# A change to a kernel

A Trainium2 kernel in Tile for eight cores. Each change is traced through the code before it is run; then its result is given, and at the end why.

## The inputs

From the reference program:

~~~python
kernel_name = 'mk_seq_preln_d1_jaxref_r8_0c5eb3'
~~~

The reference program's inputs, by name, type and shape, before any split over the cores:

~~~text
L0_attn_x: bfloat16 [32, 256, 128]
L0_attn_Wq: bfloat16 [128, 128]
L0_attn_Wk: bfloat16 [128, 128]
L0_attn_Wv: bfloat16 [128, 128]
L0_attn_Wo: bfloat16 [128, 128]
L0_ffn_gate_kernel: bfloat16 [128, 16]
L0_ffn_gate_bias: bfloat16 [16]
L0_ffn_w_gate: bfloat16 [16, 128, 64]
L0_ffn_w_up: bfloat16 [16, 128, 64]
L0_ffn_w_down: bfloat16 [16, 64, 128]
L0_ffn_sw_gate: bfloat16 [128, 128]
L0_ffn_sw_up: bfloat16 [128, 128]
L0_ffn_sw_down: bfloat16 [128, 128]
~~~

## The kernel

This version passes the check below.

~~~python
import ml_dtypes
import numpy as np
import concourse.bass as bass
import concourse.tile as tile
from concourse import mybir
from concourse.libnrt import PhysicalAddress, get_dma_mask_from_physical, logical_to_physical_core_id
from concourse.kernels.custom_comms.operand import DstId, remote_transfer
BF = mybir.dt.bfloat16
FH = mybir.dt.float16
F32 = mybir.dt.float32
ALU = mybir.AluOpType
ACTF = mybir.ActivationFunctionType
AX = mybir.AxisListType
DVE_HEADS = 5
ENG = mybir.EngineType
LIMIT = 16383.5
CORES = ("core_a", "core_b", "hbm")
def input_shard_spec():
    return {"L0_attn_x": (CORES, None, None)}
def _tables():
    ident = np.eye(128, dtype=np.float32)
    p = np.arange(128)[:, None] % 64
    up = (np.arange(128)[:, None] >= 64)
    i = np.arange(64)[None, :]
    own = (i >= p).astype(np.float32)
    nxt = (p > i).astype(np.float32)
    m0 = np.concatenate([np.where(up, nxt, own), np.where(up, own, nxt)], 1)
    m1 = np.concatenate([np.where(up, 0.0, own), np.where(up, own, nxt)], 1)
    heads = (((np.arange(128)[:, None] // 8) % 4) == np.arange(4)[None, :]).astype(np.float32)
    tie = np.broadcast_to(np.arange(16) * -1.2e-7, (128, 16)).astype(np.float32)
    j = np.arange(256)[None, :] - 128 - np.arange(128)[:, None]
    win = np.where((j <= 0) & (j > -64), 0.0, -1e30).astype(np.float32)
    return win, (np.concatenate([ident, m0, m1], 1).astype(ml_dtypes.bfloat16), ident.astype(np.float16),
            np.concatenate([heads, tie], 1).astype(np.float32))
def kernel(tc, ins, outs):
    nc = tc.nc
    out = outs[0]
    x = ins["L0_attn_x"]
    win, (tb_b, tb_h, tb_f) = _tables()
    table_b = nc.inline_tensor(tb_b, "table_b")
    table_h = nc.inline_tensor(tb_h, "table_h")
    table_f = nc.inline_tensor(tb_f, "table_f")
    table_s = nc.inline_tensor(win, "table_s")
    pk = (np.arange(64)[:, None, None, None] == (8 * np.arange(4)[:, None] + 4 * (np.arange(128)[None, :] >= 64))[None, None] + np.arange(4)[:, None, None])
    table_p = nc.inline_tensor(pk.astype(ml_dtypes.bfloat16), "table_p")
    comb_dram = nc.dram_tensor("comb_dram", [2, 16, 512], BF)
    from contextlib import ExitStack
    with ExitStack() as es:
        const = es.enter_context(tc.sbuf_pool(name="const", bufs=1))
        work = es.enter_context(tc.sbuf_pool(name="work", bufs=2))
        big = es.enter_context(tc.psum_pool(name="big", bufs=2))
        acc = es.enter_context(tc.psum_pool(name="acc", bufs=1))
        tr = acc
        nc.scalar.preload_act_table_set("natural_log_exp_and_others")
        xs = const.tile([128, 8, 128], BF, name="xs")
        xv = x[:, :, :].rearrange("b (p k) c -> p b k c", k=2)
        xb = xs[:].rearrange("p (b k) c -> p b k c", k=2)
        wn = const.tile([128, 4, 128], BF, name="wn")
        cb_t = const.tile([128, 384], BF, name="cb_t")
        idh = const.tile([128, 128], FH, name="idh")
        cf = const.tile([128, 20], F32, name="cf")
        W = {nm: ins["L0_attn_W" + nm][:, :] for nm in "qkvo"}
        nc.sync.dma_start(out=xb[:, 0], in_=xv[:, 0])
        nc.scalar.dma_start(out=cb_t[:], in_=table_b[:, :])
        nc.gpsimd.dma_start(out=idh[:], in_=table_h[:, :])
        nc.sync.dma_start(out=wn[:, 0, :], in_=W["q"])
        nc.scalar.dma_start(out=wn[:, 1, :], in_=W["k"])
        nc.gpsimd.dma_start(out=xb[:, 2], in_=xv[:, 2])
        nc.sync.dma_start(out=xb[:, 1], in_=xv[:, 1])
        nc.scalar.dma_start(out=wn[:, 2, :], in_=W["v"])
        nc.gpsimd.dma_start(out=xb[:, 3], in_=xv[:, 3])
        nc.sync.dma_start(out=cf[:], in_=table_f[:, :])
        nc.sync.dma_start(out=wn[:, 3, :], in_=W["o"])
        gk = const.tile([128, 16], BF, name="gk")
        nc.sync.dma_start(out=gk[:], in_=ins["L0_ffn_gate_kernel"][:, :])
        gb = const.tile([128, 16], BF, name="gb")
        nc.sync.dma_start(out=gb[:], in_=ins["L0_ffn_gate_bias"][:].partition_broadcast(128))
        wg = const.tile([128, 9, 128], BF, name="wg")
        wu = const.tile([128, 9, 128], BF, name="wu")
        wd = const.tile([128, 9, 128], BF, name="wd")
        for w, a, bnm in ((wg, "w_gate", "sw_gate"), (wu, "w_up", "sw_up")):
            nc.sync.dma_start(out=w[:, 0:8, :].rearrange("p a (e m) -> p (a e) m", e=2),
                              in_=ins["L0_ffn_" + a][:, :, :].rearrange("e h m -> h e m"))
            nc.sync.dma_start(out=w[:, 8, :], in_=ins["L0_ffn_" + bnm][:, :])
        nc.sync.dma_start(out=wd[:, 0:8, :], in_=ins["L0_ffn_w_down"][:, :, :].flatten_outer_dims().rearrange("(a p) h -> p a h", p=128))
        nc.sync.dma_start(out=wd[:, 8, :], in_=ins["L0_ffn_sw_down"][:, :])
        pick = const.tile([64, 4, 4, 128], BF, name="pick")
        nc.sync.dma_start(out=pick[:], in_=table_p[:, :, :, :])
        idb = cb_t[:, 0:128]
        msk = cb_t[:, 128:384].rearrange("p (k f) -> p k f", k=2)
        vz = const.tile([128, 4, 2, 16, 9], FH, name="vz")
        vf = const.tile([128, 8, 16, 9], FH, name="vf")
        ones = const.tile([128, 1], BF, name="ones")
        smask = const.tile([128, 256], F32, name="smask")
        zero = const.tile([128, 512], BF, name="zero")
        bias = const.tile([128, 16], F32, name="bias")
        kc = const.tile([128, 4], F32, name="kc")
        nc.vector.memset(kc[:, 0:2], 1e-5)
        nc.vector.memset(kc[:, 2:4], -0.5)
        nc.vector.memset(vf[:, :, :, 8], 1.0)
        nc.vector.memset(zero[:], 0.0)
        nc.gpsimd.memset(ones[:], 1.0)
        nc.gpsimd.memset(vz[0:64, :, 1], 0.0)
        nc.gpsimd.memset(vz[64:128, :, 0], 0.0)
        xn = const.tile([128, 8, 128], FH, name="xn")
        xnT = const.tile([128, 1024], FH, name="xnT")
        kT = const.tile([128, 1024], FH, name="kT")
        qT = const.tile([128, 1024], FH, name="qT")
        qm = const.tile([128, 4, 1024], FH, name="qm")
        wt = const.tile([128, 4, 128], BF, name="wt")
        x1 = const.tile([128, 8, 128], F32, name="x1")
        xn2T = const.tile([128, 8, 128], FH, name="xn2T")
        lg = const.tile([128, 8, 16], F32, name="lg")
        rls = const.tile([128, 4, 2, 16], F32, name="rls")
        mine = const.tile([128, 8, 128], BF, name="mine")
        every = [const.tile([128, 8, 512], BF, name="every%d" % k) for k in range(2)]
        scale = float(1.0 / np.sqrt(8.0))
        st_, mv_, rs_ = {}, {}, {}
        def ln_stats(key, src):
            st = work.tile([128, 2, 6], F32, name="st", bufs=3)
            mv = work.tile([128, 2, 2], F32, name="mv", bufs=3)
            for k in range(2):
                nc.vector.bn_stats(out=st[:, k, :], in_=src[:, k, :])
                nc.vector.bn_aggr(out=mv[:, k, :], in_=st[:, k, :])
            mv_[key] = mv
        def ln_rstd(key, pool=False):
            rs = work.tile([128, 2], F32, name="rs", bufs=3)
            mv = mv_[key]
            if pool:
                nc.gpsimd.tensor_tensor(out=rs[:], in0=mv[:, :, 1], in1=kc[:, 0:2], op=ALU.add)
                hold["pow"] = nc.gpsimd.tensor_tensor(out=rs[:], in0=rs[:], in1=kc[:, 2:4], op=ALU.pow)
            else:
                nc.scalar.activation(out=rs[:], in_=mv[:, :, 1], func=ACTF.Ln, bias=kc[:, 0:1])
                hold.setdefault("exps", []).append(nc.scalar.activation(out=rs[:], in_=rs[:], func=ACTF.Exp, scale=-0.5))
            rs_[key] = rs
        def ln_apply(key, src, dst, eng):
            for k in range(2):
                eng.tensor_scalar(out=dst[:, k, :], in0=src[:, k, :], scalar1=mv_[key][:, k, 0:1], scalar2=rs_[key][:, k:k + 1],
                                  op0=ALU.subtract, op1=ALU.mult)
        def xsb(b):
            return xs[:, 2 * b:2 * b + 2, :]
        def warm(n, dst):
            for _ in range(n):
                nc.tensor.matmul(dst, lhsT=zero[:, 0:128], rhs=zero[:, 0:dst.free_size()], start=False, stop=False, skip_group_check=True)
        hold = {"slow": False}
        def p_stats(b):
            ln_stats(("a", b), xsb(b))
        def p_rstd(b):
            ln_rstd(("a", b))
        def p_apply(b):
            ln_apply(("a", b), xsb(b), xn[:, 2 * b:2 * b + 2, :], nc.vector)
        def p_tr(b):
            xp = tr.tile([128, 2, 128], FH, name="xp", tag="pre")
            for k in range(2):
                nc.tensor.transpose(xp[:, k, :], xn[:, 2 * b + k, :], idh[:])
            hold["xp", b] = xp
        def p_xnT(b):
            sl = slice(256 * b, 256 * b + 256)
            nc.vector.tensor_copy(out=xnT[:, sl].rearrange("c (p k) -> c p k", k=2), in_=hold["xp", b][:].rearrange("c k p -> c p k"))
        def p_qk(b):
            sl = slice(256 * b, 256 * b + 256)
            qk = acc.tile([128, 2, 256], F32, name="qk", tag="pre")
            for k in range(2):
                nc.tensor.matmul(qk[:, k, :], lhsT=wt[:, k, :], rhs=xnT[:, sl], start=True, stop=True)
            hold["qk", b] = qk
        def p_v(b):
            vp = tr.tile([128, 2, 16, 8], F32, name="vp", tag="ffn" if b < 2 else "pre")
            for k in range(2):
                t = 2 * b + k
                nc.tensor.matmul(vp[:, k].rearrange("p h d -> p (h d)"), lhsT=xnT[:, 128 * t:128 * t + 128], rhs=wt[:, 2, :], start=True, stop=True)
            hold["vp", b] = vp
        def p_qT(b):
            nc.scalar.copy(out=qT[:, 256 * b:256 * b + 256], in_=hold["qk", b][:, 0, :])
        def p_kT(b, eng):
            eng(out=kT[:, 256 * b:256 * b + 256], in_=hold["qk", b][:, 1, :])
        def p_vf(b):
            nc.scalar.copy(out=vf[:, 2 * b:2 * b + 2, :, 0:8].rearrange("p t h d -> p (t h) d"), in_=hold["vp", b][:].rearrange("p t h d -> p (t h) d"))
            nc.gpsimd.tensor_copy(out=vz[0:64, b, 0], in_=vf[0:64, 2 * b])
            nc.gpsimd.tensor_copy(out=vz[64:128, b, 1], in_=vf[64:128, 2 * b])
        def p_qm(b):
            sl = slice(256 * b, 256 * b + 256)
            for j in range(4):
                nc.vector.tensor_scalar(out=qm[:, j, sl], in0=qT[:, sl], scalar1=cf[:, j:j + 1], scalar2=None, op0=ALU.mult)
        o_, pt_, s_ = {}, {}, {}
        def score(u):
            t, rr = u // 2, u % 2
            hf = t % 2
            s = big.tile([128, 2, 4, 128], F32, name="s", tag="big")
            s_[u] = s
            with tc.high_priority():
                for r2 in range(2):
                    r = 2 * rr + r2
                    rows = slice(32 * r, 32 * r + 32)
                    nc.tensor.matmul(s[0:64, r2, :, :], lhsT=kT[rows, 128 * t:128 * t + 64],
                                     rhs=qm[rows, :, 128 * t:128 * t + 128], start=True, stop=True, tile_position=(32 * r, 0))
                    lo = 128 * t + (128 if hf == 0 else 64)
                    base = qm[rows, :, lo:lo + 64]
                    rhs = bass.AP(base.tensor, base.offset, [base.ap[0], base.ap[1], [-64 if hf == 0 else 0, 2], base.ap[2]])
                    nc.tensor.matmul(s[64:128, r2, :, :].rearrange("p j (k i) -> p j k i", k=2), lhsT=kT[rows, 128 * t + 64:128 * t + 128],
                                     rhs=rhs, start=True, stop=True, tile_position=(32 * r, 64))
        def expo(u):
            pt = work.tile([128, 8, 128], BF, name="pt", bufs=4)
            pt_[u] = pt
            e = nc.scalar.activation(out=pt[:], in_=s_[u][:].rearrange("p r j c -> p (r j) c"), func=ACTF.Exp, scale=scale)
            if u >= 14:
                hold.setdefault("exps", []).append(e)
        def mask(u):
            pt = pt_[u]
            mk = msk[:, (u // 2) % 2, :].unsqueeze(1)
            for eng, a, n in ((nc.vector, 0, DVE_HEADS), (nc.gpsimd, DVE_HEADS, 8 - DVE_HEADS)):
                if n:
                    eng.tensor_tensor(out=pt[:, a:a + n, :], in0=pt[:, a:a + n, :], in1=mk.to_broadcast([128, n, 128]), op=ALU.mult)
        def values(u):
            t, rr = u // 2, u % 2
            b, hf = t // 2, t % 2
            if u % 4 == 0:
                o = acc.tile([128, 2, 16, 9], F32, name="o", tag="pre" if b == 3 else "o")
                o_[b] = o
                nc.tensor.matmul(o[:].rearrange("p t h d -> p (t h d)"), lhsT=zero[:, 0:128], rhs=zero[:, 0:288], start=True, stop=False, skip_group_check=True)
            o, pt = o_[b], pt_[u]
            for k in range(8):
                h = 8 * rr + k
                if hf == 0:
                    nc.tensor.matmul(o[0:64, :, h, :], lhsT=pt[:, k, 0:64], rhs=vz[:, b, :, h, :], start=False, stop=False, skip_group_check=True)
                    nc.tensor.matmul(o[64:128, 0, h, :], lhsT=pt[:, k, 64:128], rhs=vf[:, t, h, :], start=False, stop=True, skip_group_check=True)
                else:
                    nc.tensor.matmul(o[:, 1, h, :], lhsT=pt[:, k, :], rhs=vf[:, t, h, :], start=False, stop=True, skip_group_check=True)
        def f_norm(b):
            o = o_[b]
            rl = rls[:, b]
            nc.vector.reciprocal(out=rl, in_=o[:, :, :, 8])
            on = work.tile([128, 2, 16, 8], FH, name="on")
            nc.vector.tensor_tensor(out=on[:].rearrange("p t h d -> p (t h) d"), in0=o[:, :, :, 0:8].rearrange("p t h d -> p (t h) d"),
                                    in1=rl.rearrange("p t h -> p (t h)").unsqueeze(2).to_broadcast([128, 32, 8]), op=ALU.mult)
            hold["on", b] = on
        def f_otr(b):
            on = hold["on", b]
            op = tr.tile([128, 2, 128], FH, name="op", tag="wo")
            for k in range(2):
                nc.tensor.transpose(op[:, k, :], on[:, k].rearrange("p h d -> p (h d)"), idh[:])
            hold["op", b] = op
        def f_oT(b):
            oT = work.tile([128, 2, 128], FH, name="oT")
            nc.scalar.copy(out=oT[:], in_=hold["op", b][:])
            hold["oT", b] = oT
        def f_wo(b):
            ap = tr.tile([128, 2, 128], F32, name="ap", tag="wo")
            od = hold["oT", b][:].rearrange("c t p -> c (t p)").rearrange("c (p k) -> c k p", k=2)
            for k in range(2):
                nc.tensor.matmul(ap[:, k, :], lhsT=od[:, k, :], rhs=wt[:, 3, :], start=True, stop=True)
            hold["ap", b] = ap
        def f_x1(b):
            xb1 = x1[:, 2 * b:2 * b + 2, :]
            nc.vector.tensor_tensor(out=xb1, in0=hold["ap", b][:], in1=xsb(b), op=ALU.add)
            ln_stats(("f", b), xb1)
        def f_rstd(b):
            ln_rstd(("f", b), pool=(b >= 2 and not hold["slow"]))
        def f_apply(b):
            xn2 = work.tile([128, 2, 128], FH, name="xn2")
            ln_apply(("f", b), x1[:, 2 * b:2 * b + 2, :], xn2, nc.vector)
            hold["xn2", b] = xn2
        def f_tr(b):
            xp2 = tr.tile([128, 2, 128], FH, name="xp2", tag="wo" if b == 3 else "ffn")
            for k in range(2):
                nc.tensor.transpose(xp2[:, k, :], hold["xn2", b][:, k, :], idh[:])
            hold["xp2", b] = xp2
        def f_xT(b):
            nc.vector.tensor_copy(out=xn2T[:, 2 * b:2 * b + 2, :], in_=hold["xp2", b][:])
        def f_lg(b):
            lp = tr.tile([128, 2, 16], F32, name="lp", tag="wo" if b == 3 else "ffn")
            for k in range(2):
                nc.tensor.matmul(lp[:, k, :], lhsT=xn2T[:, 2 * b + k, :], rhs=gk[:], start=True, stop=True)
            hold["lp", b] = lp
        def f_sig(b):
            lb = lg[:, 2 * b:2 * b + 2, :]
            if b >= 1 or hold["slow"]:
                act = nc.scalar.activation(out=lb, in_=hold["lp", b][:], func=ACTF.Tanh, scale=0.5)
                if not hold["slow"]:
                    follow(act, hold["exps"][-1])
            else:
                e = nc.scalar.activation(out=lb, in_=hold["lp", b][:], func=ACTF.Exp, scale=-1.0)
                hold.setdefault("exps", []).append(e)
        def f_sg2(b):
            lb = lg[:, 2 * b:2 * b + 2, :]
            if b >= 1 or hold["slow"]:
                nc.vector.tensor_scalar(out=lb, in0=lb, scalar1=0.5, scalar2=0.5, op0=ALU.mult, op1=ALU.add)
            else:
                nc.vector.tensor_scalar(out=lb, in0=lb, scalar1=1.0, scalar2=None, op0=ALU.add)
                nc.vector.reciprocal(out=lb, in_=lb)
        cbs = [const.tile([128, 8, 512], BF, name="cb%d" % k) for k in range(2)]
        def router(hb):
            T = 4
            e = lg[:, 4 * hb:4 * hb + 4, :]
            sc = work.tile([128, T, 16], F32, name="sc")
            nc.vector.tensor_tensor(out=sc[:], in0=e, in1=bias[:].unsqueeze(1).to_broadcast([128, T, 16]), op=ALU.add)
            yield
            s2 = sc[:].rearrange("p t (g k) -> p (t g) k", k=2)
            hi = work.tile([128, T * 8], F32, name="hi")
            ps = work.tile([128, T * 8], F32, name="ps")
            nc.vector.tensor_tensor(out=hi[:], in0=s2[:, :, 0], in1=s2[:, :, 1], op=ALU.max)
            yield
            nc.vector.tensor_tensor(out=ps[:], in0=s2[:, :, 0], in1=s2[:, :, 1], op=ALU.add)
            yield
            h2 = hi[:].rearrange("p (g k) -> p g k", k=2)
            p2 = ps[:].rearrange("p (g k) -> p g k", k=2)
            gs = work.tile([128, T * 4], F32, name="gs")
            nc.vector.tensor_tensor(out=gs[:], in0=h2[:, :, 0], in1=h2[:, :, 1], op=ALU.add)
            yield
            nc.vector.tensor_tensor(out=gs[:], in0=gs[:], in1=p2[:, :, 0], op=ALU.max)
            yield
            nc.vector.tensor_tensor(out=gs[:], in0=gs[:], in1=p2[:, :, 1], op=ALU.max)
            yield
            g2 = gs[:].rearrange("p (g k) -> p g k", k=2)
            gh = work.tile([128, T * 2], F32, name="gh")
            gl = work.tile([128, T * 2], F32, name="gl")
            nc.vector.tensor_tensor(out=gh[:], in0=g2[:, :, 0], in1=g2[:, :, 1], op=ALU.max)
            yield
            nc.vector.tensor_tensor(out=gl[:], in0=g2[:, :, 0], in1=g2[:, :, 1], op=ALU.min)
            yield
            gh2 = gh[:].rearrange("p (g k) -> p g k", k=2)
            gl2 = gl[:].rearrange("p (g k) -> p g k", k=2)
            ta = work.tile([128, T], F32, name="ta")
            tb = work.tile([128, T], F32, name="tb")
            nc.vector.tensor_tensor(out=ta[:], in0=gh2[:, :, 0], in1=gh2[:, :, 1], op=ALU.min)
            yield
            nc.vector.tensor_tensor(out=tb[:], in0=gl2[:, :, 0], in1=gl2[:, :, 1], op=ALU.max)
            yield
            nc.vector.tensor_tensor(out=ta[:], in0=ta[:], in1=tb[:], op=ALU.max)
            yield
            gm = work.tile([128, T, 4], F32, name="gm")
            nc.vector.tensor_tensor(out=gm[:], in0=gs[:].rearrange("p (t g) -> p t g", g=4),
                                    in1=ta[:].unsqueeze(2).to_broadcast([128, T, 4]), op=ALU.is_ge)
            yield
            mk = work.tile([128, T, 16], F32, name="mk")
            nc.vector.tensor_tensor(out=mk[:].rearrange("p t (g k) -> p (t g) k", k=4), in0=sc[:].rearrange("p t (g k) -> p (t g) k", k=4),
                                    in1=gm[:].rearrange("p t g -> p (t g)").unsqueeze(2).to_broadcast([128, T * 4, 4]), op=ALU.mult)
            yield
            t8 = work.tile([128, T, 8], F32, name="t8")
            for t in range(T):
                nc.vector.max(out=t8[:, t, :], in_=mk[:, t, :])
            yield
            sm = work.tile([128, T], F32, name="sm")
            nc.vector.tensor_reduce(out=sm[:], in_=t8[:, :, 0:4], axis=AX.X, op=ALU.add)
            yield
            nc.vector.tensor_scalar(out=sm[:], in0=sm[:], scalar1=1e-20, scalar2=None, op0=ALU.add)
            yield
            nc.vector.reciprocal(out=sm[:], in_=sm[:])
            yield
            ge = work.tile([128, T, 16], F32, name="ge")
            nc.vector.tensor_tensor(out=ge[:], in0=mk[:], in1=t8[:, :, 3:4].to_broadcast([128, T, 16]), op=ALU.is_ge)
            yield
            nc.vector.scalar_tensor_tensor(out=ge[:], in0=ge[:], scalar=2.5, in1=mk[:], op0=ALU.mult, op1=ALU.mult)
            yield
            cw = work.tile([128, 16, T], BF, name="cw")
            hold["cw"] = nc.vector.tensor_tensor(out=cw[:].rearrange("p e t -> p t e"), in0=ge[:], in1=sm[:].unsqueeze(2).to_broadcast([128, T, 16]), op=ALU.mult)
            yield
            cp = acc.tile([64, 128], BF, name="cp", tag=("o", "ffn")[hb])
            nc.tensor.transpose(cp[:], cw[:].rearrange("p e t -> p (e t)"), idb)
            cT = cT_[hb]
            nc.vector.tensor_copy(out=cT[:], in_=cp[:])
            yield
            queue = nc.scalar if hold["slow"] else nc.sync
            queue.dma_start(out=comb_dram[hb].rearrange("e (t p) -> (e t) p", p=128), in_=cT[:])
            cb = cbs[hb]
            v = comb_dram[hb].rearrange("(a e) n -> e a n", e=2)
            for a0 in (0, 4)[hb:]:
                for sd in range(2):
                    queue.dma_start(out=cb[64 * sd:64 * sd + 64, a0:a0 + 4, :], in_=v[sd, a0:a0 + 4].unsqueeze(0).to_broadcast([64, 4, 512]))
        cT_ = [const.tile([64, 128], BF, name="cT%d" % k) for k in range(2)]
        cp_ = {}
        def spread(a):
            cbp = acc.tile([128, 4, 128], F32, name="cbp", tag=("wo", "ffn")[order.index(a) % 2])
            cp_[a] = cbp
            for t in range(4):
                nc.tensor.matmul(cbp[:, t, :], lhsT=pick[:, t, a, :], rhs=cT_[1][:], start=True, stop=True)
        gu_, hh_, y_ = {}, {}, {}
        def gate_up(hb, a):
            rhs = xn2T[:, 4 * hb:4 * hb + 4, :].rearrange("p t c -> p (t c)")
            if "gus" in hold:
                gu_[hb, a] = hold["gus"][moe.index((hb, a)) % 2]
            else:
                gu_[hb, a] = big.tile([128, 2, 512], F32, name="gu", tag="big")
            gu = gu_[hb, a]
            nc.tensor.matmul(gu[:, 0, :], lhsT=wg[:, a, :], rhs=rhs, start=True, stop=True)
            nc.tensor.matmul(gu[:, 1, :], lhsT=wu[:, a, :], rhs=rhs, start=True, stop=True)
        def follow(later, *earlier):
            for e in earlier:
                tc.add_manual_dep(later.ins, e.ins.name, mybir.DependencyInfo(mybir.DependencyClass.NoSync, mybir.DependencyReason.DATA))
        def hidden(hb, a):
            gu = gu_[hb, a]
            sg = work.tile([128, 512], BF, name="sg", bufs=6)
            act = nc.scalar.activation(out=sg[:], in_=gu[:, 0, :], func=ACTF.Silu)
            if not hold["slow"]:
                follow(act, *hold["exps"])
            if not hold["slow"] or hb == 0:
                hh_[hb, a] = work.tile([128, 512], BF, name="hh", bufs=20)
            hh = hh_[hb, a]
            if hb == 0 or a not in (4, 7):
                ub = work.tile([128, 512], BF, name="ub", bufs=6)
                nc.scalar.copy(out=ub[:], in_=gu[:, 1, :])
                eng = nc.gpsimd if a in ((3, 0, 2, 5, 4), (8, 3, 2))[hb] and not hold["slow"] else nc.vector
                mul = eng.tensor_tensor(out=hh[:], in0=ub[:], in1=sg[:], op=ALU.mult)
                if eng is nc.gpsimd:
                    follow(mul, hold["pow"])
            else:
                nc.vector.tensor_tensor(out=hh[:], in0=gu[:, 1, :], in1=sg[:], op=ALU.mult)
        def combine(hb, a):
            hh = hh_[hb, a]
            if a < 8:
                if hb == 1 and a < 4:
                    hold["near"] = nc.vector.tensor_tensor(out=hh[:], in0=cp_[a][:].rearrange("p t c -> p (t c)"), in1=hh[:], op=ALU.mult)
                    if order.index(a) < 3:
                        spread(order[order.index(a) + 2])
                    return
                if hb == 1 and a in (5, 4) and not hold["slow"]:
                    nc.gpsimd.tensor_tensor(out=hh[:], in0=hh[:], in1=cbs[hb][:, a, :], op=ALU.mult)
                    return
                mul = nc.vector.tensor_tensor(out=hh[:], in0=hh[:], in1=cbs[hb][:, a, :], op=ALU.mult)
                if hb == 1:
                    follow(mul, hold["near"])
                elif not hold["slow"]:
                    follow(mul, hold["cw"])
        def down(hb, a, first, last):
            if first:
                y = acc.tile([128, 4, 128], F32, name="y", tag=("o", "pre")[hb])
                y_[hb] = y
                nc.tensor.matmul(y[:].rearrange("p t c -> p (t c)"), lhsT=zero[:, 0:128], rhs=zero[:], start=True, stop=False, skip_group_check=True)
            y, hh = y_[hb], hh_[hb, a]
            for t in range(4):
                nc.tensor.matmul(y[:, t, :], lhsT=hh[:, 128 * t:128 * t + 128], rhs=wd[:, a, :], start=False, stop=last, skip_group_check=True)
            if last:
                nc.vector.tensor_tensor(out=mine[:, 4 * hb:4 * hb + 4, :], in0=y[:], in1=x1[:, 4 * hb:4 * hb + 4, :], op=ALU.add)
        cc = es.enter_context(tc.collective(replica_groups=[list(range(8))], shared_outs=[every[0][:], every[1][:]], sems=14))
        ov = out[:, :, :].rearrange("(r h b) (p k) c -> h p r b (k c)", r=8, h=2, k=2)
        def send(hb):
            src = mine[:, 4 * hb:4 * hb + 4, :]
            flat = src.rearrange("p t c -> p (t c)")
            for arm in tc.SwitchCoreId([ENG.Pool, ENG.SP]):
                rank = arm.logical % 8
                root = logical_to_physical_core_id(arm.logical - rank, arm.node_id_4, trn_type="TRN2")
                if rank:
                    pa = PhysicalAddress.from_phys(root)
                    cc.remote_dma_fused([remote_transfer(dst_ids=[DstId(rid=pa.rid, pnc=pa.pnc)],
                                                         dma_engine_mask=get_dma_mask_from_physical(arm.pa.phys, root),
                                                         remote_sem=cc.sems[7 * hb + rank - 1].sem, src=flat, dst=every[hb][:, rank, :])])
                else:
                    cc.wait_entry_barrier(synchronizes=[])
                    nc.sync.dma_start(out=ov[hb, :, 0], in_=src.rearrange("p (b k) c -> p b (k c)", k=2))
                    for r in (1, 2, 4, 5, 3, 6, 7):
                        peer = logical_to_physical_core_id(arm.logical + r, arm.node_id_4, trn_type="TRN2")
                        got = every[hb][:, r, :]
                        cc.wait_inc(cc.sems[7 * hb + r - 1], bin(get_dma_mask_from_physical(peer, arm.pa.phys)).count("1"), acquire=[got])
                        nc.sync.dma_start(out=ov[hb, :, r], in_=got.rearrange("p (b f) -> p b f", b=2))
        def slow_attention(b, sbufs):
            o = acc.tile([128, 2, 16, 9], F32, name="o", tag="o")
            o_[b] = o
            nc.tensor.matmul(o[:].rearrange("p t h d -> p (t h d)"), lhsT=zero[:, 0:128], rhs=zero[:, 0:288], start=True, stop=False, skip_group_check=True)
            for hf in range(2):
                t = 2 * b + hf
                for r in range(4):
                    rows = slice(32 * r, 32 * r + 32)
                    kts = range(1 - hf, 2)
                    k0 = 128 * kts[0]
                    s = sbufs[r % 2][:].rearrange("p a (j k) -> p (a j) k", k=256)
                    for j in range(4):
                        nc.tensor.matmul(s[:, j, k0:256], lhsT=qm[rows, j, 128 * t:128 * t + 128],
                                         rhs=kT[rows, 128 * t - 128 + k0:128 * t + 128], start=True, stop=True, tile_position=(32 * r, 0))
                    sm = work.tile([128, 4, 256], F32, name="slow_s")
                    mx = work.tile([128, 4], F32, name="slow_m")
                    pq = work.tile([128, 4, 256], FH, name="slow_p")
                    n = 256 - k0
                    nc.vector.tensor_scalar(out=sm[:, :, k0:256], in0=s[:, :, k0:256], scalar1=scale, scalar2=None, op0=ALU.mult)
                    nc.vector.tensor_tensor(out=sm[:, :, k0:256], in0=sm[:, :, k0:256], in1=smask[:, k0:256].unsqueeze(1).to_broadcast([128, 4, n]), op=ALU.add)
                    nc.vector.tensor_reduce(out=mx[:], in_=sm[:, :, k0:256], axis=AX.X, op=ALU.max)
                    nc.vector.tensor_tensor(out=sm[:, :, k0:256], in0=sm[:, :, k0:256], in1=mx[:].unsqueeze(2).to_broadcast([128, 4, n]), op=ALU.subtract)
                    nc.scalar.activation(out=pq[:, :, k0:256], in_=sm[:, :, k0:256], func=ACTF.Exp)
                    pp = acc.tile([128, 2, 4, 128], FH, name="slow_pp", tag="wo")
                    pT = work.tile([128, 2, 4, 128], FH, name="slow_pT")
                    for kt in kts:
                        for j in range(4):
                            nc.tensor.transpose(pp[:, kt, j, :], pq[:, j, 128 * kt:128 * kt + 128], idh[:])
                    nc.vector.tensor_copy(out=pT[:, kts[0]:2], in_=pp[:, kts[0]:2])
                    for kt in kts:
                        for j in range(4):
                            nc.tensor.matmul(o[:, hf, 4 * r + j, :], lhsT=pT[:, kt, j, :], rhs=vf[:, t - 1 + kt, 4 * r + j, :],
                                             start=False, stop=kt == 1, skip_group_check=True)
        def slow_path(done):
            hold["slow"] = True
            nc.scalar.dma_start(out=smask[:], in_=table_s[:, :])
            bufs = hold["gus"]
            for b in range(4):
                slow_attention(b, bufs)
                for f in (f_norm, f_otr, f_oT, f_wo, f_x1, f_rstd, f_apply, f_tr, f_xT, f_lg, f_sig, f_sg2):
                    f(b)
            for hb in range(2):
                for _ in router(hb):
                    pass
            for i, (hb, a) in enumerate(moe[:done]):
                gate_up(hb, a)
                hidden(hb, a)
                if hb == 0:
                    combine(hb, a)
                    down(hb, a, a == order[0], a == order[-1])
            for k in range(done, min(done + 2, len(moe))):
                gate_up(*moe[k])
            hold["slow"] = False
        with tc.manual_schedule(engines={ENG.PE, ENG.SP}):
            idle = acc.tile([128, 512], F32, name="idle", tag="o")
            nc.tensor.matmul(idle[:], lhsT=zero[:, 0:128], rhs=zero[:], start=True, stop=True, skip_group_check=True)
            warm(4, idle[:])
            wtp = tr.tile([128, 4, 128], BF, name="wtp", tag="wo")
            for k in range(3):
                nc.tensor.transpose(wtp[:, k, :], wn[:, k, :], idb)
            warm(1, idle[:])
            p_stats(0)
            p_rstd(0)
            nc.scalar.copy(out=wt[:, 0:3, :], in_=wtp[:, 0:3, :])
            p_apply(0)
            p_tr(0)
            warm(3, idle[:])
            p_xnT(0)
            p_qk(0)
            p_v(0)
            warm(4, idle[:])
            p_qT(0)
            p_kT(0, nc.vector.tensor_copy)
            p_qm(0)
            score(0)
            score(1)
            expo(0)
            p_stats(1)
            p_rstd(1)
            p_apply(1)
            p_tr(1)
            warm(1, idle[:])
            p_xnT(1)
            p_qk(1)
            p_vf(0)
            p_qT(1)
            p_kT(1, nc.scalar.copy)
            mask(0)
            p_qm(1)
            p_v(1)
            expo(1)
            nc.tensor.transpose(wtp[:, 3, :], wn[:, 3, :], idb)
            p_vf(1)
            nc.scalar.copy(out=wt[:, 3, :], in_=wtp[:, 3, :])
            warm(2, idle[:])
            mask(1)
            nc.gpsimd.tensor_add(out=bias[:], in0=cf[:, 4:20], in1=gb[:])
        with tc.manual_schedule(engines={ENG.SP}):
            act, dve, pe = {}, {}, {}
            def at(d, step, f, *a):
                d.setdefault(step, []).append((f, a))
            for b in (2, 3):
                z = 4 * (b - 2)
                at(dve, z, p_stats, b)
                at(act, z + 1, p_rstd, b)
                at(dve, z + 2, p_apply, b)
                at(pe, z + 2, p_tr, b)
                at(dve, z + 3, p_xnT, b)
                at(pe, z + 3, p_qk, b)
                at(pe, z + 3, p_v, b)
                at(act, z + 4, p_qT, b)
                at(act, z + 4, p_kT, b, nc.scalar.copy)
                at(act, z + 4, p_vf, b)
                at(dve, z + 5, p_qm, b)
            for b in range(4):
                z = 4 * b
                for d, k, f in ((dve, 5, f_norm), (pe, 5, f_otr), (act, 6, f_oT), (pe, 6, f_wo), (dve, 7, f_x1), (act, 8, f_rstd),
                                (dve, 8, f_apply), (pe, 8, f_tr), (dve, 9, f_xT), (pe, 9, f_lg), (act, 10, f_sig), (dve, 10, f_sg2)):
                    at(d, z + k, f, b)
            def run(d, step):
                for f, a in d.get(step, []):
                    if a[0] == 3 and step > 12:
                        with tc.high_priority():
                            f(*a)
                    else:
                        f(*a)
            order = (8, 1, 3, 0, 2, 5, 4, 6, 7)
            moe = [(hb, a) for hb in range(2) for a in order]
            LAG = 7
            gi = [0]
            chains = []
            def drain(n):
                for _ in range(n):
                    if chains:
                        try:
                            next(chains[0])
                        except StopIteration:
                            chains.pop(0)
            def gate_next():
                if gi[0] < len(moe):
                    gate_up(*moe[gi[0]])
                    gi[0] += 1
            with tc.block(schedule_with_timeline_sim=True):
                for u in range(16):
                    if u > 1:
                        expo(u)
                    if u + 2 < 16:
                        score(u + 2)
                    run(act, u)
                    run(dve, u)
                    if u > 1:
                        mask(u)
                    if u > 0:
                        values(u - 1)
                    run(pe, u)
                table = nc.scalar.preload_act_table_set("silu_and_others")
                follow(table, *hold["exps"])
                hold["exps"].append(table)
                values(15)
                for u in range(16, 25):
                    run(act, u)
                    run(dve, u)
                    run(pe, u)
                    if u == 17:
                        gate_next()
                        gate_next()
                        for _ in router(0):
                            pass
                with tc.high_priority():
                    for _ in router(1):
                        pass
                rf = rls[:].rearrange("p b t h -> p (b t h)")
                okt = work.tile([128, 128], F32, name="okt")
                cnt = work.tile([128, 1], F32, name="cnt")
                nc.vector.tensor_scalar(out=okt[:], in0=rf, scalar1=1e-25, scalar2=None, op0=ALU.is_ge)
                nc.vector.scalar_tensor_tensor(out=okt[:], in0=rf, scalar=1e25, in1=okt[:], op0=ALU.is_le, op1=ALU.mult)
                nc.vector.tensor_reduce(out=cnt[:], in_=okt[:], axis=AX.X, op=ALU.add)
                cnb = work.tile([128, 1], BF, name="cnb")
                nc.vector.tensor_copy(out=cnb[:], in_=cnt[:])
                fl = acc.tile([1, 1], F32, name="fl", tag="ffn")
                nc.tensor.matmul(fl[:], lhsT=cnb[:], rhs=ones[:], start=True, stop=True)
                fi = const.tile([1, 1], mybir.dt.int32, name="fi")
                nc.vector.tensor_scalar(out=fi[:], in0=fl[:], scalar1=LIMIT, scalar2=None, op0=ALU.is_ge)
                def moe_step(i):
                    if i < len(moe):
                        hidden(*moe[i])
                        gate_next()
                    if i >= LAG:
                        hb, a = moe[i - LAG]
                        combine(hb, a)
                        down(hb, a, a == order[0], a == order[-1])
                def rest(i0):
                    send(0)
                    spread(order[1])
                    spread(order[2])
                    for i in range(i0, len(moe) + LAG):
                        moe_step(i)
                    send(1)
                split = 9 + LAG
                for i in range(split):
                    moe_step(i)
                    if i == 8:
                        flag = nc.values_load(fi[0:1, 0:1], min_val=0, max_val=1)
            g0 = gi[0]
            hold["gus"] = sorted((gu_[moe[k]] for k in (split, split + 1)), key=lambda g: g is not gu_[moe[split + split % 2]])
            with tc.If(flag > 0) as cond:
                rest(split)
            gi[0] = g0
            with cond.Else():
                slow_path(split)
                rest(split)
~~~

## The check

Each version is built for the chip and then run in the instruction-level simulator with its race detector on. The run must end, and the outputs must be finite and agree with the reference within bounds. A version can fail by a data race, a semaphore race, a deadlock, NaN or inf, wrong values, a read of memory that it has not written, or a refusal by the build. The simulator fills memory that was never written with NaN and refuses most reads of bytes that still belong to an earlier tile. Tile gives a tile its slot at its first write; tiles of one tag take their slots in the order in which the code first writes them, while other ready work may be reordered; a deadlock over slots is found when the kernel is built.

## Change 1, to the kernel above

~~~diff
--- before.py
+++ after.py
@@ -113,7 +113,7 @@
         lg = const.tile([128, 8, 16], F32, name="lg")
         rls = const.tile([128, 4, 2, 16], F32, name="rls")
         mine = const.tile([128, 8, 128], BF, name="mine")
-        every = [const.tile([128, 8, 512], BF, name="every%d" % k) for k in range(2)]
+        every = [const.tile([128, 8, n], BF, name="every%d" % k) for k, n in enumerate((512, 256, 256))]
         scale = float(1.0 / np.sqrt(8.0))
         st_, mv_, rs_ = {}, {}, {}
         def ln_stats(key, src):
@@ -368,11 +368,14 @@
                     queue.dma_start(out=cb[64 * sd:64 * sd + 64, a0:a0 + 4, :], in_=v[sd, a0:a0 + 4].unsqueeze(0).to_broadcast([64, 4, 512]))
         cT_ = [const.tile([64, 128], BF, name="cT%d" % k) for k in range(2)]
         cp_ = {}
-        def spread(a):
-            cbp = acc.tile([128, 4, 128], F32, name="cbp", tag=("wo", "ffn")[order.index(a) % 2])
-            cp_[a] = cbp
-            for t in range(4):
-                nc.tensor.matmul(cbp[:, t, :], lhsT=pick[:, t, a, :], rhs=cT_[1][:], start=True, stop=True)
+        near = {1: (0, 0), 3: (0, 1), 0: (1, 0), 2: (1, 1)}
+        def spread(q, bank):
+            cbp = acc.tile([128, 2, 2, 128], F32, name="cbp", tag=("wo", "ffn")[bank])
+            cp_[q, bank] = cbp
+            for a, (bk, j) in near.items():
+                if bk == bank:
+                    for t in range(2):
+                        nc.tensor.matmul(cbp[:, j, t, :], lhsT=pick[:, 2 * q + t, a, :], rhs=cT_[1][:], start=True, stop=True)
         gu_, hh_, y_ = {}, {}, {}
         def gate_up(hb, a):
             rhs = xn2T[:, 4 * hb:4 * hb + 4, :].rearrange("p t c -> p (t c)")
@@ -407,19 +410,32 @@
         def combine(hb, a):
             hh = hh_[hb, a]
             if a < 8:
-                if hb == 1 and a < 4:
-                    hold["near"] = nc.vector.tensor_tensor(out=hh[:], in0=cp_[a][:].rearrange("p t c -> p (t c)"), in1=hh[:], op=ALU.mult)
-                    if order.index(a) < 3:
-                        spread(order[order.index(a) + 2])
-                    return
-                if hb == 1 and a in (5, 4) and not hold["slow"]:
-                    nc.gpsimd.tensor_tensor(out=hh[:], in0=hh[:], in1=cbs[hb][:, a, :], op=ALU.mult)
-                    return
                 mul = nc.vector.tensor_tensor(out=hh[:], in0=hh[:], in1=cbs[hb][:, a, :], op=ALU.mult)
-                if hb == 1:
-                    follow(mul, hold["near"])
-                elif not hold["slow"]:
+                if not hold["slow"]:
                     follow(mul, hold["cw"])
+        def combine_part(q, a):
+            cols = slice(256 * q, 256 * q + 256)
+            hh = hh_[1, a][:, cols]
+            if a in near:
+                bank, j = near[a]
+                hold["near"] = nc.vector.tensor_tensor(out=hh, in0=cp_[q, bank][:, j].rearrange("p t c -> p (t c)"), in1=hh, op=ALU.mult)
+                if j == 1 and q == 0:
+                    spread(1, bank)
+            elif a in (5, 4) and not hold["slow"]:
+                nc.gpsimd.tensor_tensor(out=hh, in0=hh, in1=cbs[1][:, a, cols], op=ALU.mult)
+            elif a < 8:
+                follow(nc.vector.tensor_tensor(out=hh, in0=hh, in1=cbs[1][:, a, cols], op=ALU.mult), hold["near"])
+        def down_part(q, a, first, last):
+            if first:
+                y = acc.tile([128, 2, 128], F32, name="yq", tag=("pre", "o")[q])
+                y_[1, q] = y
+                nc.tensor.matmul(y[:].rearrange("p t c -> p (t c)"), lhsT=zero[:, 0:128], rhs=zero[:, 0:256], start=True, stop=False, skip_group_check=True)
+            y, hh = y_[1, q], hh_[1, a]
+            for t in range(2):
+                c = 256 * q + 128 * t
+                nc.tensor.matmul(y[:, t, :], lhsT=hh[:, c:c + 128], rhs=wd[:, a, :], start=False, stop=last, skip_group_check=True)
+            if last:
+                nc.vector.tensor_tensor(out=mine[:, 4 + 2 * q:6 + 2 * q, :], in0=y[:], in1=x1[:, 4 + 2 * q:6 + 2 * q, :], op=ALU.add)
         def down(hb, a, first, last):
             if first:
                 y = acc.tile([128, 4, 128], F32, name="y", tag=("o", "pre")[hb])
@@ -430,10 +446,12 @@
                 nc.tensor.matmul(y[:, t, :], lhsT=hh[:, 128 * t:128 * t + 128], rhs=wd[:, a, :], start=False, stop=last, skip_group_check=True)
             if last:
                 nc.vector.tensor_tensor(out=mine[:, 4 * hb:4 * hb + 4, :], in0=y[:], in1=x1[:, 4 * hb:4 * hb + 4, :], op=ALU.add)
-        cc = es.enter_context(tc.collective(replica_groups=[list(range(8))], shared_outs=[every[0][:], every[1][:]], sems=14))
-        ov = out[:, :, :].rearrange("(r h b) (p k) c -> h p r b (k c)", r=8, h=2, k=2)
-        def send(hb):
-            src = mine[:, 4 * hb:4 * hb + 4, :]
+        cc = es.enter_context(tc.collective(replica_groups=[list(range(8))], shared_outs=[e[:] for e in every], sems=21))
+        ov = out[:, :, :].rearrange("(r b) (p k) c -> p r b (k c)", r=8, k=2)
+        parts = ((0, 2), (2, 3), (3, 4))
+        def send(part):
+            b0, b1 = parts[part]
+            src = mine[:, 2 * b0:2 * b1, :]
             flat = src.rearrange("p t c -> p (t c)")
             for arm in tc.SwitchCoreId([ENG.Pool, ENG.SP]):
                 rank = arm.logical % 8
@@ -442,15 +460,19 @@
                     pa = PhysicalAddress.from_phys(root)
                     cc.remote_dma_fused([remote_transfer(dst_ids=[DstId(rid=pa.rid, pnc=pa.pnc)],
                                                          dma_engine_mask=get_dma_mask_from_physical(arm.pa.phys, root),
-                                                         remote_sem=cc.sems[7 * hb + rank - 1].sem, src=flat, dst=every[hb][:, rank, :])])
+                                                         remote_sem=cc.sems[7 * part + rank - 1].sem, src=flat, dst=every[part][:, rank, :])])
                 else:
                     cc.wait_entry_barrier(synchronizes=[])
-                    nc.sync.dma_start(out=ov[hb, :, 0], in_=src.rearrange("p (b k) c -> p b (k c)", k=2))
-                    for r in (1, 2, 4, 5, 3, 6, 7):
-                        peer = logical_to_physical_core_id(arm.logical + r, arm.node_id_4, trn_type="TRN2")
-                        got = every[hb][:, r, :]
-                        cc.wait_inc(cc.sems[7 * hb + r - 1], bin(get_dma_mask_from_physical(peer, arm.pa.phys)).count("1"), acquire=[got])
-                        nc.sync.dma_start(out=ov[hb, :, r], in_=got.rearrange("p (b f) -> p b f", b=2))
+                    nc.sync.dma_start(out=ov[:, 0, b0:b1], in_=src.rearrange("p (b k) c -> p b (k c)", k=2))
+                    for group in ((1,), (2,), (4,), (5,), (3,), (6,), (7,)) if part == 0 else ((1, 2), (4, 5), (3,), (6, 7)):
+                        for r in group:
+                            peer = logical_to_physical_core_id(arm.logical + r, arm.node_id_4, trn_type="TRN2")
+                            cc.wait_inc(cc.sems[7 * part + r - 1], bin(get_dma_mask_from_physical(peer, arm.pa.phys)).count("1"), acquire=[every[part][:, r, :]])
+                        r0, r1 = group[0], group[-1] + 1
+                        if part == 0:
+                            nc.sync.dma_start(out=ov[:, r0, b0:b1], in_=every[part][:, r0, :].rearrange("p (b f) -> p b f", f=256))
+                        else:
+                            nc.sync.dma_start(out=ov[:, r0:r1, b0], in_=every[part][:, r0:r1, :])
         def slow_attention(b, sbufs):
             o = acc.tile([128, 2, 16, 9], F32, name="o", tag="o")
             o_[b] = o
@@ -593,22 +615,22 @@
                 if gi[0] < len(moe):
                     gate_up(*moe[gi[0]])
                     gi[0] += 1
+            for u in range(16):
+                if u > 1:
+                    expo(u)
+                if u + 2 < 16:
+                    score(u + 2)
+                run(act, u)
+                run(dve, u)
+                if u > 1:
+                    mask(u)
+                if u > 0:
+                    values(u - 1)
+                run(pe, u)
+            table = nc.scalar.preload_act_table_set("silu_and_others")
+            follow(table, *hold["exps"])
+            hold["exps"].append(table)
             with tc.block(schedule_with_timeline_sim=True):
-                for u in range(16):
-                    if u > 1:
-                        expo(u)
-                    if u + 2 < 16:
-                        score(u + 2)
-                    run(act, u)
-                    run(dve, u)
-                    if u > 1:
-                        mask(u)
-                    if u > 0:
-                        values(u - 1)
-                    run(pe, u)
-                table = nc.scalar.preload_act_table_set("silu_and_others")
-                follow(table, *hold["exps"])
-                hold["exps"].append(table)
                 values(15)
                 for u in range(16, 25):
                     run(act, u)
@@ -644,11 +666,16 @@
                         down(hb, a, a == order[0], a == order[-1])
                 def rest(i0):
                     send(0)
-                    spread(order[1])
-                    spread(order[2])
-                    for i in range(i0, len(moe) + LAG):
-                        moe_step(i)
-                    send(1)
+                    for i in range(i0, len(moe)):
+                        hidden(*moe[i])
+                        gate_next()
+                    spread(0, 0)
+                    spread(0, 1)
+                    for q in range(2):
+                        for a in order:
+                            combine_part(q, a)
+                            down_part(q, a, a == order[0], a == order[-1])
+                        send(1 + q)
                 split = 9 + LAG
                 for i in range(split):
                     moe_step(i)
~~~

### Trace

1. The diff, hunk by hunk.
 - `every`: two [128, 8, 512] BF tiles become three, of widths 512, 256, 256.
 - `spread(q, bank)`: a [128, 2, 2, 128] F32 PSUM tile, tag "wo" or "ffn", holding two experts for half the tokens. `near` maps an expert to (bank, j).
 - `combine` keeps the plain multiply. `combine_part` and `down_part` work on 256 columns. `yq` has tag "pre" for q=0 and "o" for q=1.
 - Collective: three shared outs, 21 semaphores. `ov` loses its h axis, `send(part)` covers b ranges 0-2, 2-3, 3-4, and some output DMAs merge two ranks.
 - The 16-step attention loop and the silu table preload leave `tc.block(...)`, which now starts at `values(15)`.
 - `rest`: send(0), remaining `hidden`, two spreads, then two passes with send(1) and send(2).

2. Space. `every` was 2·8·512·2 = 16384 B per partition. It is now 8192 + 4096 + 4096 = 16384 B. The PSUM tile `cbp` is 2·2·128·4 = 2048 B, exactly one bank; `yq` is 1024 B in one bank. No new PSUM tag appears, so there is no growth there.

3. Spread indices. `pk` selects row 8a + 4(m≥64) + t, with t on axis 1 and a on axis 2. `cT_[1]` rows come from "p e t -> p (e t)", i.e. 4e + t, and e = 2a + (m≥64) gives the same row. `pick[:, 2 * q + t, a, :]` gives t = 0,1 for q=0 and 2,3 for q=1. The consumer reads `cp_[q, bank][:, j]`, [128, 2, 128] flattened to 256, against `hh_[1, a][:, 256q:256q+256]`. Columns of hh are (t c), so the token tiles match.

4. Do four start=True matmuls in one bank destroy each other? By the Trainium skill's PSUM page, `first_mm` clears bits over the bank, not data. Each matmul writes its own 128 columns once and nothing accumulates onto them, so the data stay.

5. Slot order of cbp. In `order` = (8,1,3,0,2,5,4,6,7), q=0: a=8 does nothing; a=1 reads bank 0, j=0; a=3 reads j=1 and then calls `spread(1, 0)`. Both readers of the old "wo" tile stand before the new first write. a=0 and a=2 do the same for "ffn", with spread(1,1) after a=2. For q=1 the condition `q == 0` stops further spreads. Before `rest`, "wo" last held `lp` of b=3 and "ffn" last held `fl`, which the `fi` instruction reads in the block. No tile is needed after its successor's first write.

6. Is every expert weighted exactly once per half? q=0: 1,3,0,2 through cbp; 5,4 on GpSimd; 6,7 on VectorE; 8 unweighted as before. q=1 covers the other 256 columns. `router(1)` loads `cb` with `a0 in (0, 4)[1:]` = 4 only, so cbs[1] holds a=4..7, just those read. The GpSimd operands `hh` and `cbs` are both SBUF. The near product has one PSUM input, `cp_`. Its output goes to SBUF, so bf16 is legal.

7. Does the main path still call the old `combine` for hb=1? `split` is 16 and LAG 7, so moe_step(7) through moe_step(15) combine moe[0] through moe[8], all hb=0. `slow_path` guards with `if hb == 0`. So `follow(mul, hold["cw"])` alone suffices. `hold["near"]` is set at a=1 before a=6 uses it, in each branch.

8. Are all inputs made before the passes? gi starts at 2 and moe_step(0..15) bring it to 18. `rest(16)` runs hidden for moe[16] and moe[17], from `hold["gus"]` in the slow branch's case recomputed by `gate_up`. Nine hb=1 hh tiles exist before the passes. Slots: 9 live hb=1 tiles in the fast case; in the slow branch 7 old, up to 9 new hb=0 and 2 more make 18, within bufs=20.

9. Accumulation. `yq` starts with a zero matmul over 256 columns (start=True), which clears the bank and sets those bits. Then nine experts × two matmuls with start=False add. On trn2 the set bits make them accumulate. Tag "pre" last held o_[3], read by `f_norm(3)`; tag "o" last held y of hb=0, read at step 15, or in the slow branch again inside it. Both are free. q=1's multiplies touch hh columns 256-511 while PE reads 0-255 for q=0: disjoint.

10. Final add: `mine[:, 4+2q:6+2q]` is 4:6 then 6:8. `send(1)` reads 2·2:2·3 = 4:6, `send(2)` reads 6:8, `send(0)` reads 0:4. Each part is complete before its send is traced.

11. Output view. "(r b) (p k) c" with r=8 gives b=4, the old h,b pair being 2h+b. Part 0: `ov[:, r0, 0:2]` is [128, 2, 256], source "p (b f)" with f=256 is [128, 2, 256]. Part 1, group (1,2): r0=1, r1=3, `ov[:, 1:3, 2]` is [128, 2, 256], source `every[1][:, 1:3, :]` the same. Groups (1,3), (4,6), (3,4), (6,8) cover ranks 1..7 once.

12. Semaphores. The index 7·part + rank − 1 runs 0-6, 7-13, 14-20, so 21 suffice and none is shared between two transfers. Each is waited on once per branch by its popcount. Could the merged DMA read rank 2 before it lands? The inner loop waits for both ranks and acquires both regions before the `dma_start`, on the SP queue in manual order. It closes.

13. `wait_entry_barrier` is now called three times on the root instead of twice. Its body is not printed, and the Trainium skill does not say; two calls already show it is not single-use, but this remains a small residue.

14. Hang through send(1) between the passes? On non-root cores Pool waits for mine 4:6, which needs the q=0 Pool products for a=5,4, traced earlier. The q=1 Pool products come later and nothing in q=0 needs them. On the root, SP waits for peers, whose sends do not depend on the root's later work. No cycle.

15. Loop moved out of the block. Could default ordering create a slot cycle? Step 3: qk(2) is written, then vp(2) on the same tag "pre". vp waits for `p_qT(2)` and `p_kT(2)`, traced at step 4. Those need only qk, and expo(4) ahead of them needs score(4), emitted at step 2. Middle: f_norm(1) at step 9 needs values(7), emitted at step 8; o(2) is first written at step 9 after that read. Last: o(3), tag "pre", first written at step 13; the earlier vp(3) was read at step 8. No cycle.

16. Do tiles cross the new boundary badly? pt_[15] and o_[3] are written outside and used by `values(15)` inside. In the earlier form pt_[0] and s_[1] crossed likewise as dataflow, and Tile records the dependencies on tiles. `table` follows all `exps` traced so far, and no Ln or Exp of the normal path is traced after it. `hold["pow"]` is set at step 16, before its use.

17. Weighing. No certain fault was found. The riskiest new access is the two-rank read of `every[part][:, r0:r1, :]`, closed by `for r in group` with its `wait_inc(... acquire=...)` before the DMA. Residual risk lies in unseen builder behaviour for the third send and the rescheduled loop. The forecast is a pass.

Verdict before the run: it passes the check (chance of passing: 83 in 100).

### Result

The version passed the check.

## Why change 1 passed

A near version deadlocked:

~~~text
concourse.bass_interp.DeadlockException: Deadlock detected!
Tile vp_368 (needed by I-369, InstMatmult from kernel.py::170) is waiting for a slot of tag 'pre' of pool 'acc' (bufs=1); all of that tag's slots are held by qk_365.
If the tiles on a line above must be live at the same time, raise bufs= for their tag or give some of them another tag.
Core 0, ins I-370, InstMatmult from kernel.py::170 deadlocked waiting for instruction I-369, InstMatmult from kernel.py::170 to start in instruction I-370
Core 0, ins I-371, BassTileConditionalBlock from kernel.py::608 deadlocked waiting for instruction I-369, InstMatmult from kernel.py::170 to complete in instruction I-371
[cut]
~~~

From that version to this one (the hunks that bear on the fault; 6 others are left out):

~~~diff
--- before.py
+++ after.py
@@ -594,5 +616,5 @@
                     gate_up(*moe[gi[0]])
                     gi[0] += 1
-            for u in range(4):
+            for u in range(16):
                 if u > 1:
                     expo(u)
@@ -606,20 +628,8 @@
                     values(u - 1)
                 run(pe, u)
+            table = nc.scalar.preload_act_table_set("silu_and_others")
+            follow(table, *hold["exps"])
+            hold["exps"].append(table)
             with tc.block(schedule_with_timeline_sim=True):
-                for u in range(4, 16):
-                    if u > 1:
-                        expo(u)
-                    if u + 2 < 16:
-                        score(u + 2)
-                    run(act, u)
-                    run(dve, u)
-                    if u > 1:
-                        mask(u)
-                    if u > 0:
-                        values(u - 1)
-                    run(pe, u)
-                table = nc.scalar.preload_act_table_set("silu_and_others")
-                follow(table, *hold["exps"])
-                hold["exps"].append(table)
                 values(15)
                 for u in range(16, 25):
~~~

The risky place is the boundary of `with tc.block(schedule_with_timeline_sim=True)`. At step 3 `p_qk(2)` and then `p_v(2)` take tag "pre" of `acc`, which has `bufs=1`. The readers that free `qk` are `p_qT(2)` and `p_kT(2)`, at step 4.

The near version cut the loop there: `for u in range(4)` outside, `for u in range(4, 16)` inside. Its message says that `vp_368` waits for the slot held by `qk_365`, and that the `BassTileConditionalBlock` waits for I-369 to complete. The readers sit in that block, so the cycle closes. Tile found it while building.

Here `for u in range(16)` stands wholly outside, so both readers are free to run before `vp` is written. In the original the whole loop stood inside.

The new cut leaves no such pair. `qk` and `vp` of b=3 are read by step 8, `s_[15]` by `expo(15)` at step 15, and `ap` of b=2 by `f_x1` at step 15. `o_[3]` crosses holding "pre", but nothing outside the block wants that slot before the block has run.

Rule, from the message: a slot wanted by an instruction that the block waits for cannot be freed by a reader inside that block.

On a chip. No chip run of this version is shown, and a pass in the simulator leaves that open.

The trace in hindsight. The forecast was right. Step 15 decided it: it tested the very pair `vp`/`qk`, but never weighed the block as one unit.

Step 16, "pt_[0] and s_[1] crossed likewise", is false: `expo(1)` reads `s_[1]` in the first manual schedule; `pt_[0]` and `pt_[1]` crossed. It also checked data, not held slots.

Step 12, "The inner loop waits for both ranks", is false: `cc.wait_inc` executes nothing there; the DMA waits through `acquire=`.

Step 5, ""ffn" last held `fl`", is false for the Else arm: `router(1)` writes `cp` there later, and `cT` is copied from it.

Step 13 rested on an unprinted body; the simulator pass settles the third barrier call for the checker only.

To carry over. When work moves across a `tc.block` boundary, list each single-slot tag whose next tile is first written before the block and check that the old tile's last reader is not inside it.
